# A change to a kernel

A Trainium2 kernel in raw Bass for eight cores. Each change is traced through the code before it is run; then its result is given, and at the end why.

## The inputs

From the reference program:

~~~python
kernel_name = 'mk_prb_d1_jaxref_1024_ba21f0'
def setup_inputs(seed: int = 0):
    np.random.seed(seed)
    _w = jnp.asarray
    def _L0_attn_setup():
        import jax, jax.numpy as jnp
        import numpy as np
        D_MODEL = 1024
        N_HEADS = 16
        HEAD_DIM = D_MODEL // N_HEADS
        ROPE_BASE = 10000.0
        def _rope_tables(T, dtype=jnp.float32):
            half = HEAD_DIM // 2
            inv_freq = 1.0 / ROPE_BASE ** (jnp.arange(0, HEAD_DIM, 2, dtype=jnp.float32) / HEAD_DIM)
            t = jnp.arange(T, dtype=jnp.float32)
            freqs = jnp.einsum('i,j->ij', t, inv_freq)
            return (jnp.cos(freqs).astype(dtype), jnp.sin(freqs).astype(dtype))
        def _apply_rotary(x, cos, sin):
            B, T, H, D = x.shape
            xr = x.reshape(B, T, H, D // 2, 2)
            x0, x1 = (xr[..., 0], xr[..., 1])
            c = cos[None, :, None, :]
            s = sin[None, :, None, :]
            out = jnp.stack([x0 * c - x1 * s, x0 * s + x1 * c], axis=-1)
            return out.reshape(B, T, H, D)
        key = jax.random.key(seed)
        ks = jax.random.split(key, 5)
        x = jax.random.normal(ks[0], (4, 1024, D_MODEL), dtype=jnp.float32)
        init = 1.0 / np.sqrt(D_MODEL)
        Wq = jax.random.uniform(ks[1], (D_MODEL, D_MODEL), jnp.float32, -init, init)
        Wk = jax.random.uniform(ks[2], (D_MODEL, D_MODEL), jnp.float32, -init, init)
        Wv = jax.random.uniform(ks[3], (D_MODEL, D_MODEL), jnp.float32, -init, init)
        Wo = jax.random.uniform(ks[4], (D_MODEL, D_MODEL), jnp.float32, -init, init)
        return {'x': x, 'Wq': Wq, 'Wk': Wk, 'Wv': Wv, 'Wo': Wo}
    _L0_attn_in = _L0_attn_setup()
    def _L0_ffn_setup():
        import jax, jax.numpy as jnp
        import numpy as np
        EMB_DIM = 1024
        HIDDEN = int(2 / 3 * 4 * EMB_DIM)
        NUM_EXPERTS = 8
        TOP_K = 2
        B, S = (4, 1024)
        key = jax.random.key(seed)
        ks = jax.random.split(key, 5)
        sc = 1.0 / np.sqrt(EMB_DIM)
        sh = 1.0 / np.sqrt(HIDDEN)
        return {'x': jax.random.normal(ks[0], (B, S, EMB_DIM), dtype=jnp.float32), 'Wg': jax.random.normal(ks[1], (NUM_EXPERTS, EMB_DIM), dtype=jnp.float32) * sc, 'W1': jax.random.normal(ks[2], (NUM_EXPERTS, HIDDEN, EMB_DIM), dtype=jnp.float32) * sc, 'W2': jax.random.normal(ks[3], (NUM_EXPERTS, HIDDEN, EMB_DIM), dtype=jnp.float32) * sc, 'W3': jax.random.normal(ks[4], (NUM_EXPERTS, EMB_DIM, HIDDEN), dtype=jnp.float32) * sh}
    _L0_ffn_in = _L0_ffn_setup()
    _d = {
        "L0_attn_x": _L0_attn_in["x"],
        "L0_attn_Wq": _L0_attn_in["Wq"],
        "L0_attn_Wk": _L0_attn_in["Wk"],
        "L0_attn_Wv": _L0_attn_in["Wv"],
        "L0_attn_Wo": _L0_attn_in["Wo"],
        "L0_ffn_Wg": _L0_ffn_in["Wg"],
        "L0_ffn_W1": _L0_ffn_in["W1"],
        "L0_ffn_W2": _L0_ffn_in["W2"],
        "L0_ffn_W3": _L0_ffn_in["W3"],
    }
    _x0 = _d["L0_attn_x"]
    _d["L0_attn_x"] = jax.random.normal(jax.random.fold_in(jax.random.key(seed), 1), (8, 2048, 1024), dtype=_x0.dtype)
    del _x0
    return _d
~~~

## The kernel

This version passes the check below. Parts that the changes do not touch are left out, as marked.

~~~python
import contextlib
import numpy as np
import concourse.bacc as bacc
import concourse.bass as bass
import concourse.mybir as mybir
from concourse.bass_utils import run_bass_kernel_spmd
F32 = mybir.dt.float32
BF16 = mybir.dt.bfloat16
I32 = mybir.dt.int32
AF = mybir.ActivationFunctionType
ALU = mybir.AluOpType
AX = mybir.AxisListType
T = 2048
D = 1024
KC = 8
NB = 16
NT = 4
NHP = 8
E = 8
HCH = 22
EPS = 1e-5
SCALE = 0.125
NBLK = 39
SLOTS = NBLK * 128
NPAIR = 20
NGRP = 5
HG = ((0, 6), (6, 12), (12, 17), (17, 22))
NQUAD = 10
NH = 8
NPT = 10
LAG = 2
ONES2 = float(np.array([0x3F803F80], np.uint32).view(np.float32)[0])
AHEAD = 3
ORDER = (1, 3, 6, 9, 12, 15, 14, 13, 11, 10, 8, 7, 5, 4, 2, 0)
NC_LN = 4
NC_MID = 9
NC_HALF = ((0, 0, 1, 1, 1, 2, 1, 2, 1, 2, 1, 1, 1, 1, 0, 0),
           (0, 0, 0, 0, 0, 1, 1, 1, 2, 1, 1, 1, 1, 1, 0, 0))
A_XN = 0
A_QA = 32768
A_KA = 65536
A_V = 98304
A_AO = 131584
A_W = 164352
A_PT = 180736
A_C1 = 190976
A_TMP = 193536
A_KEEP = 211968
A_END = 212800
A_XW = (201216, 205312, 180736, 184832)
A_RES = 188928
A_AOT = 197120
A_XG = 32768
A_W12 = (0, 112640)
A_W3 = ([145408 + c * 8192 for c in range(6)],
        [0, 8192, 16384, 24576, 112640, 120832])
A_SCR = 202752
A_HQ = (194560, 129024, 200704)
A_CMB = 145408
def n_ch(p):
    return (ORDER[p] + 4) // 4 if p < NB else 0
def groups_until(p, h):
    return sum(NH * n_ch(i) for i in range(p)) + h * n_ch(p)
def group_at(g):
    p = sum(groups_until(i, NH) <= g for i in range(NB))
    g -= groups_until(p, 0)
    return p, g // n_ch(p), g % n_ch(p)
def quad_blocks(q):
    return range(q * 4, min(q * 4 + 4, NBLK))
NPAIRS = HCH * NPAIR
NUNIT = 8 * NBLK
CH_HALF = sum(NH * n_ch(q) + 1 for q in range(NB))
GR_HALF = sum(NH * n_ch(q) for q in range(NB))
def build_nc():
# ... lines 75 to 80 left out
    wg_r = dt("wg_r", [128, 64], F32, kind="ExternalInput").ap()
    w12_l = dt("w12_l", [HCH, KC, 128, 2048], F32, kind="ExternalInput").ap()
    w3_l = dt("w3_l", [2, HCH, 128, 4096], F32, kind="ExternalInput").ap()
    ct_in = dt("ct", [128, 512], F32, kind="ExternalInput").ap()
# ... lines 85 to 92 left out
    res_d = dt("res_d", [T, D], F32).ap()
    mr_d = dt("mr_d", [2 * NB, NH, 256], BF16).ap()
    w3_b = dt("w3_b", [2, HCH, 128, 4096], BF16).ap()
    with contextlib.ExitStack() as ctx:
        en = ctx.enter_context
        base = (nc.sbuf_base + 31) // 32 * 32
        en(nc.sbuf_tensor("arena", [128, A_END], mybir.dt.uint8))
        def at(name, shape, dtype, off):
            return nc.alloc_sbuf_tensor_at(name, shape, dtype, offset=base + off)
        xn = at("xn", [128, KC * T], BF16, A_XN)
        xt = [at(f"xt{b}", [128, D], F32, A_QA + b * 4096) for b in range(NB)]
        xnr = at("xnr", [128, NB * D], BF16, A_AO)
# ... lines 105 to 119 left out
        ao = at("ao", [128, NB * D], BF16, A_AO)
        wv = [at(f"wv{k}", [128, 1024], BF16, A_PT + k * 2048 if k < 5 else A_AO + (k - 5) * 2048)
              for k in range(KC)]
        wqk = at("wqk", [128, 8192], BF16, A_W)
        wo = [at(f"wo{i}", [128, D], BF16, A_W + i * 2048) for i in range(NHP)]
# ... lines 125 to 138 left out
        xgr = [at(f"xgr{i}", [128, D], BF16, 112640 + i * 2048) for i in range(8)]
        xgT = at("xgT", [128, KC * SLOTS], BF16, A_XG)
        w12 = [[at(f"w12_{s}_{k}", [128, 2048], BF16, A_W12[s] + k * 4096) for k in range(KC)]
               for s in range(2)]
        sil = [at(f"sil{i}", [128, 256], F32, A_SCR + i * 1024) for i in range(2)]
        hid = [at(f"hid{i}", [128, 256], BF16, A_SCR + 2048 + i * 512) for i in range(4)]
        hst = [at(f"hst{i}", [128, 1024], BF16, A_SCR + 4096 + i * 2048) for i in range(2)]
        w3 = [[at(f"w3_{s}_{c}", [128, 4096], BF16, A_W3[s][c]) for c in range(6)]
              for s in range(2)]
        hq = [at(f"hq{i}", [128, 6 * 512], BF16, A_HQ[i]) for i in range(3)]
        yac = at("yac", [128, NBLK * 512], F32, A_XG)
        ya = [at(f"ya{i}", [128, 512], F32, 135168 + i * 2048) for i in range(2)]
        yb = [at(f"yb{i}", [128, 512], F32, 139264 + i * 2048) for i in range(2)]
        rb = [at(f"rb{i}", [128, 512], F32, (143360, 206848)[i]) for i in range(2)]
        ya2 = [at(f"yat{i}", [128, 512], F32, A_CMB + i * 2048) for i in range(8)]
        yb2 = [at(f"ybt{i}", [128, 512], F32, A_CMB + 16384 + i * 2048) for i in range(8)]
        rb2 = [at(f"rbt{i}", [128, 512], F32, A_CMB + 32768 + i * 2048) for i in range(8)]
        pp = en(nc.psum_tensor("pp", [128, 4096], F32))
        def sem(n):
            return en(nc.semaphore(n))
        c_i128f, c_tri, c_wgr, c_rc = sem("c_i128f"), sem("c_tri"), sem("c_wgr"), sem("c_rc")
        c_ct, c_st, c_i128b = sem("c_ct"), sem("c_st"), sem("c_i128b")
        d_x = [sem(f"d_x{g}") for g in range(4)]
        d_wqk, d_wv = sem("d_wqk"), sem("d_wv")
        d_wo, d_zero, d_scat = sem("d_wo"), sem("d_zero"), sem("d_scat")
        d_xgr = [sem(f"d_xgr{r}") for r in range(8)]
        d_mr, d_mw, d_qz = (sem("d_mr0"), sem("d_mr1")), sem("d_mw"), sem("d_qz")
        d_xw = [sem(f"d_xw{i}") for i in range(4)]
        d_res = (sem("d_res0"), sem("d_res1"))
        d_w12 = (sem("d_w120"), sem("d_w121"))
        d_hst = (sem("d_hst0"), sem("d_hst1"))
        d_w3 = (sem("d_w30"), sem("d_w31"))
        d_hq = [sem(f"d_hq{i}") for i in range(3)]
        d_y = sem("d_y")
        d_cv = [sem(f"d_cv{i}") for i in range(8)]
        d_g = (sem("d_g0"), sem("d_g1"))
        d_g2 = [sem(f"d_g2{i}") for i in range(8)]
        d_rb = (sem("d_rb0"), sem("d_rb1"))
        d_rb2 = [sem(f"d_rb2{i}") for i in range(8)]
        d_out = (sem("d_out0"), sem("d_out1"))
        d_out2 = [sem(f"d_out2{i}") for i in range(8)]
        g_zero, g_ones = sem("g_zero"), sem("g_ones")
        v_step = sem("v_step")
        v_var, v_xn, v_xnf = sem("v_var"), sem("v_xn"), sem("v_xnf")
        v_mask, v_dm, v_rt = sem("v_mask"), sem("v_dm"), sem("v_rt")
        a_sd, a_xnr, a_xn, a_e2 = sem("a_sd"), sem("a_xnr"), sem("a_xn"), sem("a_e2")
        p_xt, p_gate, p_rank = sem("p_xt"), sem("p_gate"), sem("p_rank")
        p_qk, p_qt, p_v, p_s1, p_s2, p_pv = (sem("p_qk"), sem("p_qt"), sem("p_v"), sem("p_s1"),
                                             sem("p_s2"), sem("p_pv"))
        v_rps, v_rp, v_mx, v_nm, v_ao = sem("v_rps"), sem("v_rp"), sem("v_mx"), sem("v_nm"), sem("v_ao")
        a_qt, a_v, a_ex, a_aot = sem("a_qt"), sem("a_v"), sem("a_ex"), sem("a_aot")
        p_xg, a_xg = sem("p_xg"), sem("a_xg")
        p_aot, p_wo, v_wo = sem("p_aot"), sem("p_wo"), sem("v_wo")
        p_h, p_tp, a_sil, a_ev, v_hid = sem("p_h"), sem("p_tp"), sem("a_sil"), sem("a_ev"), sem("v_hid")
        p_y, v_y, v_cmb = sem("p_y"), sem("v_y"), sem("v_cmb")
        block = en(nc.Block())
        xn_kt = xn[:].rearrange("p (k t) -> p k t", k=KC)
        qa_ht = qa[:].rearrange("p (h t) -> p h t", h=NH)
        ka_ht = ka[:].rearrange("p (h t) -> p h t", h=NH)
        va_bh = va[:].rearrange("p (b h c) -> p b h c", b=NB, h=16)
        ao_bh = ao[:].rearrange("p (b h c) -> p b h c", b=NB, h=16)
        xgT_ks = xgT[:].rearrange("p (k t) -> p k t", k=KC)
        yac_jn = yac[:].rearrange("p (j n) -> p j n", j=NBLK)
        gate_ps = pp[:, 3584:3712]
        rank_ps = pp[:, 3840:3976]
        @block.sync
        def _(e):
            def load_hq(n_quad):
                c0, c1 = HG[n_quad // NQUAD % 4]
                q = n_quad % NQUAD
                w = len(quad_blocks(q)) * 128
                hv = hq[n_quad % 3][:].rearrange("p (c t) -> p c t", c=6)
                e.dma_start(hv[:, 0:c1 - c0, 0:w],
                            hid_d[q, :, c0:c1, 0:w]
                            ).then_inc(d_hq[n_quad % 3], 16)
# ... lines 214 to 221 left out
            e.dma_start(snt[:], st_in).then_inc(c_st, 16)
            e.wait_ge(g_zero, 1)
            for j in range(NBLK):
                e.dma_start(xg[j * 128:(j + 1) * 128, :], zt[:]).then_inc(d_zero, 16)
            for half in range(2):
                if half == 1:
                    e.wait_ge(p_s2, GR_HALF)
                    e.dma_start(qa[64:66, :], qa[66:68, :]).then_inc(d_qz, 16)
                    e.wait_ge(p_qt, 2 * NB)
                    e.wait_ge(v_rp, 2 * NB)
                    for b in range(2):
                        e.dma_start(xw[b][:], x_in[b * 128:(b + 1) * 128, :]).then_inc(d_xw[b], 16)
                for p in range(NB):
                    e.wait_ge(v_mx, half * CH_HALF + groups_until(p, NH) + n_ch(p + 1) + p + 1)
                    e.dma_start(mr_d[half * NB + p], mrow[:]).then_inc(d_mw, 16)
                    e.wait_ge(d_mw, 16 * (half * NB + p + 1))
                    if half == 1 and p == 0:
                        e.wait_ge(d_qz, 16)
                    qb = ORDER[p]
                    e.dma_start(qa_ht[64:66, :, qb * 128:(qb + 1) * 128],
                                mr_d[half * NB + p].rearrange("h (r t) -> r h t", r=2)).then_inc(d_mr[p % 2], 16)
            e.wait_ge(p_pv, 2 * GR_HALF)
            e.wait_ge(d_scat, 16 * 2 * NB)
            e.wait_ge(v_ao, 4 * NB)
            for b in range(2, 4):
                e.dma_start(xw[b][:], x_in[b * 128:(b + 1) * 128, :]).then_inc(d_xw[b], 16)
            def load_rows(j):
                if j >= 8:
                    e.wait_ge(p_xg, j - 7)
                e.dma_start(xgr[j % 8][:], xg[j * 128:(j + 1) * 128, :]).then_inc(d_xgr[j % 8], 16)
            for j in range(8):
                load_rows(j)
            for b in range(NB):
                for j in range(8 + b * 2, min(10 + b * 2, NBLK)):
                    load_rows(j)
                e.wait_ge(v_wo, 2 * (b + 1))
                e.dma_start(res_d[b * 128:(b + 1) * 128, :], rs[b % 2][:]).then_inc(d_res[b % 2], 16)
                if b + 4 < NB:
                    e.dma_start(xw[b % 4][:],
                                x_in[(b + 4) * 128:(b + 5) * 128, :]).then_inc(d_xw[b % 4], 16)
            for c in range(HCH):
                for gi in range(NGRP):
                    g = c * NGRP + gi
                    e.wait_ge(a_ev, g + 1)
                    e.dma_start(hid_d[2 * gi:2 * gi + 2, :, c, :].rearrange("q p t -> p q t"),
                                hst[g % 2][:].rearrange("p (q t) -> p q t", q=2)).then_inc(d_hst[g % 2], 16)
                if c == 10:
                    for i in range(2):
                        e.wait_ge(d_hst[i], 16 * (((c + 1) * NGRP + 1 - i) // 2))
                    load_hq(0)
                if c == HCH - 2:
                    e.wait_ge(p_h, NPAIR * (HCH - 1))
                    e.wait_ge(d_cv[1], 16 * (HG[1][1] - HG[1][0]))
                    for cc in range(4):
                        e.dma_start(w3[1][cc][:], w3_b[0, HG[1][0] + cc]).then_inc(d_w3[1], 16)
# ... lines 277 to 284 left out
            for n_quad in range(1, 8 * NQUAD):
# ... lines 286 to 288 left out
                if n_quad >= 3:
                    po = n_quad - 3
                    e.wait_ge(p_y, (po // NQUAD) * NBLK + min((po % NQUAD) * 4 + 4, NBLK))
                load_hq(n_quad)
            for i in range(2):
# ... lines 294 to 297 left out
        def _(e):
            def cast_w3(m):
                h, c = m // HCH, m % HCH
                gh = sum(c >= c1 for _, c1 in HG)
                e.dma_start(w3_b[h, c], w3_l[h, c]).then_inc(d_cv[h * 4 + gh], 16)
# ... lines 303 to 326 left out
            for b in range(NB):
# ... lines 328 to 331 left out
                e.wait_ge(d_scat, 16 * 2 * (b + 1))
                if b >= 3 and b % 2 == 1 and b < 15:
                    cast_w3(m)
                    m += 1
                if b == 2:
                    for k in range(KC):
                        e.dma_start(wv[k][:], wv_l[:, k * 1024:(k + 1) * 1024]).then_inc(d_wv, 16)
            for half in range(2):
                if half == 0:
                    e.wait_ge(p_qk, NB)
                    for i in range(4):
                        e.dma_start(wqk[:, i * 2048:(i + 1) * 2048],
                                    wqk_l[1, :, i * 2048:(i + 1) * 2048]).then_inc(d_wqk, 16)
                else:
                    e.wait_ge(p_s2, GR_HALF)
                    for _ in range(NC_MID):
                        cast_w3(m)
                        m += 1
                    e.wait_ge(p_qk, 2 * NB)
                    e.wait_ge(p_v, NB)
                for p in range(NB):
                    if half == 1 or NC_HALF[half][p] > 0:
                        pm = min(p + 2, NB - 1)
                        e.wait_ge(d_mr[pm % 2], 16 * (half * NB // 2 + pm // 2 + 1))
                    if half == 1 and p == 2:
                        for i in range(NHP):
                            e.dma_start(wo[i][:], wo_r[i]).then_inc(d_wo, 16)
                    if half == 1 and p in (3, 4):
                        for k in range((p - 3) * 4, (p - 2) * 4):
                            e.dma_start(w12[0][k][:], w12_l[0, k]).then_inc(d_w12[0], 16)
                    for _ in range(NC_HALF[half][p]):
                        cast_w3(m)
                        m += 1
            e.wait_ge(p_wo, 2 * NB)
            e.wait_ge(p_xg, NBLK)
            for c in range(1, HCH):
                if c >= 2:
                    e.wait_ge(p_h, NPAIR * (c - 1))
                for k in range(KC):
                    e.dma_start(w12[c % 2][k][:], w12_l[c, k]).then_inc(d_w12[c % 2], 16)
            e.wait_ge(d_y, 16 * NQUAD)
            e.wait_ge(a_ev, HCH * NGRP)
            for i in range(2):
                e.wait_ge(d_hst[i], 16 * HCH * NGRP // 2)
# ... lines 376 to 392 left out
        def _(e):
            e.wait_ge(c_i128f, 16)
            e.wait_ge(c_wgr, 16)
            def gate(b):
                e.wait_ge(v_xnf, b + 1)
                for kc in range(KC):
                    r = e.matmul(pp[:, 3584 + b * 8:3592 + b * 8],
                                 xnf[b % 2][:, kc * 128:(kc + 1) * 128],
                                 wgr[:, kc * 8:(kc + 1) * 8], start=kc == 0, stop=kc == KC - 1)
                r.then_inc(p_gate, 1)
            for b in range(NB):
# ... lines 404 to 406 left out
                o = (b % 2) * 1024
                for kc in range(KC):
                    r = e.transpose(pp[:, o + kc * 128:o + (kc + 1) * 128],
                                    xt[b][:, kc * 128:(kc + 1) * 128], i128f[:])
# ... lines 411 to 429 left out
            def head_transposes(half, b):
                m = half * NB + b
                e.wait_ge(v_rp, m + 1)
                if m > 0:
                    e.wait_ge(a_qt, m)
                for i in range(16):
                    tp = pp[:, (4 + i // 8) * 512:(5 + i // 8) * 512].bitcast(BF16)
                    r = e.transpose(tp[0:64, (i % 8) * 128:(i % 8 + 1) * 128],
                                    qkr[m % 2][:, i * 64:(i + 1) * 64], i128b[:])
                r.then_inc(p_qt, 1)
            def project_qk(half):
                e.wait_ge(d_wqk, 64 * (half + 1))
                for b in range(NB):
                    m = half * NB + b
                    if b >= 2:
                        e.wait_ge(v_rps, m - 1)
                    for n in range(2):
                        o = (m % 2) * 1024 + n * 512
                        for k in range(KC):
                            r = e.matmul(pp[:, o:o + 512],
                                         xn[:, k * T + b * 128:k * T + (b + 1) * 128],
                                         wqk[:, k * 1024 + n * 512:k * 1024 + (n + 1) * 512],
                                         start=k == 0, stop=k == KC - 1)
                    r.then_inc(p_qk, 1)
                    if b > 0:
                        head_transposes(half, b - 1)
                head_transposes(half, NB - 1)
            project_qk(0)
            e.wait_ge(d_wv, 16 * KC)
            e.wait_ge(v_rps, NB)
            for b in range(NB):
                if b >= 2:
                    e.wait_ge(a_v, b - 1)
                for n in range(2):
                    o = (b % 2) * 1024 + n * 512
                    for k in range(KC):
                        r = e.matmul(pp[:, o:o + 512],
                                     xn[:, k * T + b * 128:k * T + (b + 1) * 128],
                                     wv[k][:, n * 512:(n + 1) * 512],
                                     start=k == 0, stop=k == KC - 1)
                r.then_inc(p_v, 1)
            for i in range(NBLK):
                e.reg_load(reg_e[i], tab[0:1, i:i + 1])
            n1 = 0
            n2 = 0
            npv = 0
            e.wait_ge(g_ones, 3)
            e.wait_ge(a_v, NB)
            def scores(p, h, c):
                nonlocal n1
                q = ORDER[p]
                w = min(512, (q + 1) * 128 - c * 512)
                last = c == n_ch(p) - 1
                o = (n1 % 3) * 512
                if n1 >= 3:
                    e.wait_ge(v_mx, n1 - 2)
                r = e.matmul(pp[:, o:o + w], qa_ht[:, h, q * 128:(q + 1) * 128],
                             ka_ht[:, h, c * 512:c * 512 + w], start=True, stop=not last)
                if last:
                    r = e.matmul(pp[:, o + w - 128:o + w], i128b[:], tri[:, 0:128],
                                 start=False, stop=True)
                r.then_inc(p_s1, 1)
                n1 += 1
            def max_rows(half, p):
                nonlocal n1
                o = (n1 % 3) * 512
                e.wait_ge(v_nm, half * NB + p + 1)
                e.wait_ge(v_mx, n1 - 2)
                e.transpose(pp[0:8, o:o + 128], nm[:, (p % 4) * 8:(p % 4) * 8 + 8],
                            i128f[:]).then_inc(p_s1, 1)
                n1 += 1
            def weighted(half, g, p, h, c):
                nonlocal npv
                q = ORDER[p]
                s = (half * NB + p) * 2 + h // 4
                if h % 4 == 0 and c == 0 and s >= 2:
                    e.wait_ge(v_ao, s - 1)
                e.wait_ge(a_ex, g + 1)
                o = (6 + s % 2) * 512 + (h % 4) * 65
                for kb in range(c * 4, min(c * 4 + 4, q + 1)):
                    r = e.matmul(pp[:, o:o + 65], pt[g % NPT][:, (kb - c * 4) * 128:(kb - c * 4 + 1) * 128],
                                 va_bh[:, kb, half * 8 + h, :], start=kb == 0, stop=kb == q)
                r.then_inc(p_pv, 1)
                npv += 1
            def turned(half, p, h, c):
                nonlocal n2
                q = ORDER[p]
                o = (3 + n2 % 3) * 512
                if n2 >= 3:
                    e.wait_ge(a_ex, n2 - 2)
                for kb in range(c * 4, min(c * 4 + 4, q + 1)):
                    oo = o + (kb - c * 4) * 128
                    r = e.matmul(pp[:, oo:oo + 128], ka_ht[:, h, kb * 128:(kb + 1) * 128],
                                 qa_ht[:, h, q * 128:(q + 1) * 128], start=True, stop=kb != q)
                    if kb == q:
                        r = e.matmul(pp[:, oo:oo + 128], i128b[:], tri[:, 128:256],
                                     start=False, stop=True)
                r.then_inc(p_s2, 1)
                n2 += 1
                lag = n2 - 1 - LAG
                if lag >= half * GR_HALF:
                    weighted(half, lag, *group_at(lag - half * GR_HALF))
            for half in range(2):
                if half == 1:
                    e.wait_ge(v_mx, CH_HALF)
                    e.wait_ge(a_ex, GR_HALF)
                    project_qk(1)
                    e.wait_ge(v_rps, 2 * NB)
                    e.wait_ge(d_qz, 16)
                e.wait_ge(a_qt, (half + 1) * NB)
                for i in range(-AHEAD, NB):
                    p = i + AHEAD
                    n_t = n_ch(i) if i >= 0 else 0
                    if i >= 0:
                        e.wait_ge(d_mr[i % 2], 16 * (half * NB // 2 + i // 2 + 1))
                    for h in range(NH):
                        if h == 0 and p == NB:
                            max_rows(half, NB - 1)
                        for c in range(max(n_ch(p), n_t)):
                            if c < n_ch(p):
                                scores(p, h, c)
                                if h == 0 and p > 0 and c == n_ch(p) - 1:
                                    max_rows(half, p - 1)
                            if c < n_t:
                                turned(half, i, h, c)
                for g in range((half + 1) * GR_HALF - LAG, (half + 1) * GR_HALF):
                    weighted(half, g, *group_at(g - half * GR_HALF))
            e.wait_ge(d_wo, 16 * NHP)
            e.wait_ge(v_mx, 2 * CH_HALF)
            def rows_out(b):
                e.wait_ge(a_aot, b + 1)
                if b >= 2:
                    e.wait_ge(v_wo, 2 * (b - 1))
                for n in range(2):
                    o = (b % 2) * 1024 + n * 512
                    for hp in range(NHP):
                        r = e.matmul(pp[:, o:o + 512], aot[b % 2][:, hp * 128:(hp + 1) * 128],
                                     wo[hp][:, n * 512:(n + 1) * 512],
                                     start=hp == 0, stop=hp == NHP - 1)
                    r.then_inc(p_wo, 1)
            def turn_rows(j):
                e.wait_ge(d_xgr[j % 8], 16 * (j // 8 + 1))
                if j >= 2:
                    e.wait_ge(a_xg, j - 1)
                tp = pp[:, (6 + j % 2) * 512:(7 + j % 2) * 512].bitcast(BF16)
                for k in range(KC):
                    r = e.transpose(tp[:, k * 128:(k + 1) * 128], xgr[j % 8][:, k * 128:(k + 1) * 128], i128b[:])
                r.then_inc(p_xg, 1)
            e.wait_ge(a_ex, 2 * GR_HALF)
            for b in range(NB):
                e.wait_ge(v_ao, 4 * NB)
                if b >= 2:
                    e.wait_ge(a_aot, b - 1)
                tp = pp[:, (4 + b % 2) * 512:(5 + b % 2) * 512].bitcast(BF16)
                for hp in range(NHP):
                    r = e.transpose(tp[:, hp * 128:(hp + 1) * 128],
                                    ao[:, b * D + hp * 128:b * D + (hp + 1) * 128], i128b[:])
                r.then_inc(p_aot, 1)
                if b > 0:
                    turn_rows(b * 2 - 2)
                    turn_rows(b * 2 - 1)
                    rows_out(b - 1)
            turn_rows(NB * 2 - 2)
            turn_rows(NB * 2 - 1)
            rows_out(NB - 1)
            for j in range(NB * 2, NBLK):
                turn_rows(j)
            e.wait_ge(v_wo, 2 * NB)
            e.wait_ge(a_aot, NB)
            def transposes(n):
                c, pi = n // NPAIR, n % NPAIR
                g = n // 4
                if pi % 4 == 0 and g >= 2:
                    e.wait_ge(a_ev, g - 1)
                e.wait_ge(v_hid, n + 1)
                tp = pp[:, (4 + g % 2) * 512:(5 + g % 2) * 512].bitcast(BF16)
                for j in range(min(2, NBLK - pi * 2)):
                    o = (pi % 4) * 256 + j * 128
                    r = e.transpose(tp[:, o:o + 128], hid[n % 4][:, j * 128:(j + 1) * 128], i128b[:])
                r.then_inc(p_tp, 1)
            for n in range(NPAIRS):
                c, pi = n // NPAIR, n % NPAIR
                if pi == 0:
                    e.wait_ge(d_w12[c % 2], 16 * KC * (c // 2 + 1))
                if n >= 4:
                    e.wait_ge(v_hid, n - 3)
                for j in range(min(2, NBLK - pi * 2)):
                    i = pi * 2 + j
                    if c == 0:
                        e.wait_ge(a_xg, i + 1)
                    v = e.snap(reg_e[i], min_val=0, max_val=1792)
                    for k in range(KC):
                        e.compute_val(v * 2 + (base + A_W12[c % 2] + k * 4096))
                    po = (n % 4) * 512 + j * 256
                    for k in range(KC):
                        r = e.matmul(pp[:, po:po + 256],
                                     xgT[:, k * SLOTS + i * 128:k * SLOTS + (i + 1) * 128],
                                     w12[c % 2][k][:, bass.ds(v, 256)],
                                     start=k == 0, stop=k == KC - 1)
                r.then_inc(p_h, 1)
                if n >= 2:
# ... lines 631 to 659 left out
        def _(e):
            def rows(b):
                e.wait_ge(v_xn, b + 1)
                e.copy(xnr[:, b * D:(b + 1) * D], xt[b][:]).then_inc(a_xnr, 1)
            def cols(b):
                e.wait_ge(v_xnf, b + 1)
                e.copy(xn_kt[:, :, b * 128:(b + 1) * 128],
                       xnf[b % 2][:].rearrange("p (k t) -> p k t", k=KC)).then_inc(a_xn, 1)
            for g in range(4):
                e.wait_ge(v_var, g + 1)
# ... lines 670 to 678 left out
            e.wait_ge(v_dm, 1)
            e.activation(gts[:, 32:48], gts[:, 48:64], AF.Exp).then_inc(a_e2, 1)
            e.wait_ge(p_xt, NB)
            def head_evicts(half, b):
                m = half * NB + b
                e.wait_ge(p_qt, m + 1)
                tq = pp[0:64, 2048:2560].bitcast(BF16).rearrange("p (h t) -> p h t", h=NH)
                tk = pp[0:64, 2560:3072].bitcast(BF16).rearrange("p (h t) -> p h t", h=NH)
                e.activation(qa_ht[0:64, :, b * 128:(b + 1) * 128], tq, AF.Copy, scale=SCALE)
                e.copy(ka_ht[0:64, :, b * 128:(b + 1) * 128], tk).then_inc(a_qt, 1)
            n2 = 0
            for half in range(2):
                if half == 1:
                    e.wait_ge(p_s2, GR_HALF)
                    e.wait_ge(p_s1, CH_HALF)
                for b in range(NB):
                    head_evicts(half, b)
                if half == 0:
                    for b in range(NB):
                        e.wait_ge(p_v, b + 1)
                        o = (b % 2) * 1024
                        e.copy(va_bh[:, b, :, 0:64],
                               pp[:, o:o + 1024].rearrange("p (h c) -> p h c", h=16)).then_inc(a_v, 1)
                for p in range(NB):
                    for h in range(NH):
                        for c in range(n_ch(p)):
                            w = min(512, (ORDER[p] + 1) * 128 - c * 512)
                            e.wait_ge(p_s2, n2 + 1)
                            if n2 >= NPT:
                                e.wait_ge(p_pv, n2 - NPT + 1)
                            o = (3 + n2 % 3) * 512
                            e.activation(pt[n2 % NPT][:, 0:w], pp[:, o:o + w], AF.Exp).then_inc(a_ex, 1)
                            n2 += 1
            def turned_rows(j):
                e.wait_ge(p_xg, j + 1)
                tp = pp[:, (6 + j % 2) * 512:(7 + j % 2) * 512].bitcast(BF16)
                e.copy(xgT_ks[:, :, j * 128:(j + 1) * 128],
                       tp.rearrange("p (k t) -> p k t", k=KC)).then_inc(a_xg, 1)
            for b in range(NB):
                e.wait_ge(p_aot, b + 1)
                if b >= 2:
                    e.wait_ge(p_wo, 2 * (b - 1))
                tp = pp[:, (4 + b % 2) * 512:(5 + b % 2) * 512].bitcast(BF16)
                e.copy(aot[b % 2][:], tp).then_inc(a_aot, 1)
                if b > 0:
                    turned_rows(b * 2 - 2)
                    turned_rows(b * 2 - 1)
            for j in range(NB * 2 - 2, NBLK):
                turned_rows(j)
            def evict(g):
                w = min(1024, SLOTS - (g % NGRP) * 1024)
                e.wait_ge(p_tp, g * 4 + 4)
                if g >= 2:
                    e.wait_ge(d_hst[g % 2], 16 * (g // 2))
                tp = pp[:, (4 + g % 2) * 512:(5 + g % 2) * 512].bitcast(BF16)
                e.copy(hst[g % 2][:, 0:w], tp[:, 0:w]).then_inc(a_ev, 1)
            e.wait_ge(v_wo, 2 * NB)
            for n in range(NPAIRS):
                w = min(2, NBLK - (n % NPAIR) * 2)
                e.wait_ge(p_h, n + 1)
                if n >= 2:
                    e.wait_ge(v_hid, n - 1)
                hv = pp[:, (n % 4) * 512:(n % 4) * 512 + 512].rearrange("p (j s) -> p j s", j=2)
                e.activation(sil[n % 2][:].rearrange("p (j s) -> p j s", j=2)[:, 0:w, :],
                             hv[:, 0:w, 0:128], AF.Silu).then_inc(a_sil, 1)
                if n % 4 == 1 and n >= 5:
                    evict(n // 4 - 1)
            evict(HCH * NGRP - 1)
            def store_y(h, q):
                blks = quad_blocks(q)
                e.wait_ge(v_y, (h * 4 + 3) * NBLK + blks[-1] + 1)
                e.dma_start(y_d[h][blks[0] * 128:(blks[-1] + 1) * 128, :]
                            .rearrange("(j p) n -> p j n", p=128),
                            yac_jn[:, blks[0]:blks[-1] + 1, :]).then_inc(d_y, 16)
            def load_w3(i, cc):
                h, (c0, c1) = i // 4, HG[i % 4]
                if cc < c1 - c0:
                    e.wait_ge(d_cv[i], 16 * (c1 - c0))
                    e.dma_start(w3[i % 2][cc][:], w3_b[h, c0 + cc]).then_inc(d_w3[i % 2], 16)
            def res_half(tb):
                e.dma_start(rb[tb % 2][:], res_d[tb * 128:(tb + 1) * 128, 0:512]).then_inc(d_rb[tb % 2], 16)
            def out_half(tb):
                e.wait_ge(v_cmb, tb + 1)
                e.dma_start(out[tb * 128:(tb + 1) * 128, 0:512], ya[tb % 2][:]).then_inc(d_out[tb % 2], 16)
# ... lines 763 to 768 left out
            for s in range(1, 7):
# ... lines 770 to 772 left out
                for i in range(NBLK):
                    if i % 5 == 0 and i <= 25:
                        e.wait_ge(p_y, s * NBLK + i)
                        load_w3(s + 1, i // 5)
                    if s == 3 and i % 4 == 3:
                        store_y(0, i // 4)
                    if s in (4, 5) and i >= 13 and (i - 13) * 2 % 7 < 2:
                        tb = (s - 4) * 8 + (i - 13) * 2 // 7
                        out_half(tb)
# ... lines 782 to 797 left out
        def _(e):
            n_step = 0
            def step(r):
                nonlocal n_step
                n_step += 1
                r.then_inc(v_step, 1)
                e.wait_ge(v_step, n_step)
            mv = lnst[:, 0:32].rearrange("p (b s) -> p b s", s=2)
            def stats(g):
                e.wait_ge(d_x[g], 16 * 4)
                for b in range(g * 4, g * 4 + 4):
                    e.bn_stats(bns[:, b * 12:b * 12 + 6], xt[b][:, 0:512])
                    r = e.bn_stats(bns[:, b * 12 + 6:b * 12 + 12], xt[b][:, 512:1024])
                step(r)
                for b in range(g * 4, g * 4 + 4):
                    r = e.bn_aggr(lnst[:, b * 2:b * 2 + 2], bns[:, b * 12:b * 12 + 12])
                step(r)
                e.tensor_scalar(lnst[:, 48 + g * 4:52 + g * 4], mv[:, g * 4:g * 4 + 4, 1], EPS, None,
                                ALU.add).then_inc(v_var, 1)
            def norm(g):
                e.wait_ge(a_sd, g + 1)
                step(e.reciprocal(lnst[:, 64 + g * 4:68 + g * 4], lnst[:, 32 + g * 4:36 + g * 4]))
                step(e.scalar_tensor_tensor(lnst[:, 80 + g * 4:84 + g * 4], mv[:, g * 4:g * 4 + 4, 0],
                                            -1.0, lnst[:, 64 + g * 4:68 + g * 4], ALU.mult, ALU.mult))
                for b in range(g * 4, g * 4 + 4):
                    e.tensor_scalar(xt[b][:], xt[b][:], lnst[:, 64 + b:65 + b], lnst[:, 80 + b:81 + b],
                                    ALU.mult, ALU.add).then_inc(v_xn, 1)
            def gather_cols(b):
                e.wait_ge(p_xt, b + 1)
                if b >= 2:
                    e.wait_ge(p_gate, b - 1)
                    e.wait_ge(a_xn, b - 1)
                o = (b % 2) * 1024
                e.tensor_copy(xnf[b % 2][:], pp[:, o:o + 1024]).then_inc(v_xnf, 1)
# ... lines 832 to 838 left out
            def be(i):
                return rt[i][:, 0:128].rearrange("p (b e) -> p b e", e=8)
            def cb(a):
                return a.unsqueeze(2).to_broadcast([128, NB, 8])
# ... lines 843 to 895 left out
            def rope(half):
                for b in range(NB):
                    m = half * NB + b
                    ps = pp[:, (m % 2) * 1024:(m % 2) * 1024 + 1024]
                    cs = cst[:, b * 32:(b + 1) * 32].unsqueeze(1).to_broadcast([128, 32, 32])
                    sn = snt[:, b * 64:(b + 1) * 64].rearrange("p (s f) -> p s f", s=2)
                    pg = ps.rearrange("p (g s f) -> p g s f", g=16, s=2)
                    tg = t2[:].rearrange("p (g s f) -> p g s f", g=16, s=2)
                    e.wait_ge(p_qk, m + 1)
                    e.tensor_tensor(t1[:].rearrange("p (g f) -> p g f", g=32),
                                    ps.rearrange("p (g f) -> p g f", g=32), cs, ALU.mult)
                    for s in range(2):
                        r = e.tensor_tensor(tg[:, :, s, :], pg[:, :, 1 - s, :],
                                            sn[:, s, :].unsqueeze(1).to_broadcast([128, 16, 32]), ALU.mult)
                    r.then_inc(v_rps, 1)
                    e.wait_ge(v_rps, m + 1)
                    if m >= 2:
                        e.wait_ge(p_qt, m - 1)
                    e.tensor_tensor(qkr[m % 2][:], t1[:], t2[:], ALU.add).then_inc(v_rp, 1)
                    e.wait_ge(v_rp, m + 1)
            n1 = 0
            cm_hc = cmx[:].rearrange("p (s h c) -> p s h c", s=4, h=NH)
            def maxima(p, h):
                nonlocal n1
                for c in range(n_ch(p)):
                    w = min(512, (ORDER[p] + 1) * 128 - c * 512)
                    o = (n1 % 3) * 512
                    e.wait_ge(p_s1, n1 + 1)
                    e.reduce_max(cm_hc[:, p % 4, h, c:c + 1], pp[:, o:o + w], axis=AX.X).then_inc(v_mx, 1)
                    n1 += 1
            def neg_max(p):
                e.wait_ge(v_mx, n1)
                e.reduce_max(nm[:, (p % 4) * 8:(p % 4) * 8 + 8], cm_hc[:, p % 4, :, 0:n_ch(p)],
                             axis=AX.X, negate=True).then_inc(v_nm, 1)
            def max_rows(half, p):
                nonlocal n1
                o = (n1 % 3) * 512
                e.wait_ge(p_s1, n1 + 1)
                if half * NB + p >= 1:
                    e.wait_ge(d_mw, 16 * (half * NB + p))
                step(e.tensor_copy(mrow[0:8, 0:128], pp[0:8, o:o + 128]))
                e.tensor_tensor(mrow[0:8, 128:256], pp[0:8, o:o + 128], mrow[0:8, 0:128],
                                ALU.subtract).then_inc(v_mx, 1)
                n1 += 1
            def attended(half, p, s):
                u = (half * NB + p) * 2 + s
                e.wait_ge(p_pv, half * GR_HALF + groups_until(p, s * 4 + 4))
                o = (6 + u % 2) * 512
                ps = pp[:, o:o + 260].rearrange("p (h c) -> p h c", h=4)
                ri = rinv[:, (u % 2) * 4:(u % 2) * 4 + 4]
                if u >= 2:
                    e.wait_ge(v_ao, u - 1)
                step(e.reciprocal(ri, ps[:, :, 64]))
                e.tensor_tensor(ao_bh[:, ORDER[p], half * 8 + s * 4:half * 8 + s * 4 + 4, :], ps[:, :, 0:64],
                                ri.unsqueeze(2).to_broadcast([128, 4, 64]),
                                ALU.mult).then_inc(v_ao, 1)
            for half in range(2):
                rope(half)
                e.wait_ge(d_scat, 16 * 2 * NB)
                for i in range(-AHEAD, NB):
                    p = i + AHEAD
                    for h in range(NH):
                        if p < NB:
                            maxima(p, h)
                        if h == 0 and 0 < p <= NB:
                            max_rows(half, p - 1)
                        if h == 2 and i > 0:
                            attended(half, i - 1, 1)
                        if h == 6 and i >= 0:
                            attended(half, i, 0)
                    if p < NB:
                        neg_max(p)
                attended(half, NB - 1, 1)
            for b in range(NB):
                e.wait_ge(d_xw[b % 4], 16 * (b // 4 + 1))
                if b >= 2:
                    e.wait_ge(d_res[b % 2], 16 * (b // 2))
                for n in range(2):
                    k = b * 2 + n
                    o = (b % 2) * 1024 + n * 512
                    e.wait_ge(p_wo, k + 1)
# ... lines 977 to 979 left out
            for n in range(NPAIRS):
                w = min(2, NBLK - (n % NPAIR) * 2)
                e.wait_ge(a_sil, n + 1)
                if n >= 4:
# ... lines 984 to 988 left out
            def combine(tb):
                p = tb % 2
                e.wait_ge(d_rb[p], 16 * (tb // 2 + 1))
                e.wait_ge(d_g[p], 32 * (tb // 2 + 1))
                step(e.scalar_tensor_tensor(ya[p][:], ya[p][:], gts[:, tb:tb + 1], rb[p][:],
                                            ALU.mult, ALU.add))
                e.scalar_tensor_tensor(ya[p][:], yb[p][:], gts[:, 16 + tb:17 + tb], ya[p][:],
                                       ALU.mult, ALU.add).then_inc(v_cmb, 1)
            n_cmb = 0
            for s in range(8):
                for i in range(NBLK):
# ... lines 1000 to 1007 left out
                    else:
                        e.wait_ge(v_y, u - NBLK + 1)
                        e.tensor_tensor(yj, yj, pp[:, bank * 512:(bank + 1) * 512],
                                        ALU.add).then_inc(v_y, 1)
                    if s in (4, 5) and i >= 10 and (i - 10) * 2 // 7 > n_cmb - (s - 4) * 8 - 1 and n_cmb < (s - 3) * 8:
                        combine(n_cmb)
                        n_cmb += 1
# ... lines 1015 to 1023 left out
def _moving(w):
    return np.ascontiguousarray(w.T.reshape(8, 128, -1).transpose(1, 0, 2)).reshape(128, -1)
def _pairs_apart(w):
    return w.reshape(16, 32, 2, 1024).transpose(0, 2, 1, 3).reshape(1024, 1024)
def kernel(L0_attn_x, L0_attn_Wq, L0_attn_Wk, L0_attn_Wv, L0_attn_Wo,
# ... lines 1029 to 1044 left out
    HPAD = HCH * 128
# ... lines 1046 to 1070 left out
    rc[:, 0:128] = np.tile(8.0 - np.arange(8), 16)[None, :]
    rc[:, 128:256] = np.tile(128.0 * np.arange(16), 8)[None, :]
# ... lines 1073 to 1085 left out
~~~

## The check

Each version is built for the chip and then run in the instruction-level simulator with its race detector on. The run must end, and the outputs must be finite and agree with the reference within bounds. A version can fail by a data race, a semaphore race, a deadlock, NaN or inf, wrong values, a read of memory that it has not written, or a refusal by the build. The simulator fills memory that was never written with NaN and refuses most reads of bytes that still belong to an earlier tile.

## Change 1, to the kernel above

~~~diff
--- before.py
+++ after.py
@@ -30,12 +30,12 @@
 NPT = 10
 LAG = 2
 ONES2 = float(np.array([0x3F803F80], np.uint32).view(np.float32)[0])
-AHEAD = 3
+AHEAD = (5, 3)
 ORDER = (1, 3, 6, 9, 12, 15, 14, 13, 11, 10, 8, 7, 5, 4, 2, 0)
 NC_LN = 4
-NC_MID = 9
-NC_HALF = ((0, 0, 1, 1, 1, 2, 1, 2, 1, 2, 1, 1, 1, 1, 0, 0),
-           (0, 0, 0, 0, 0, 1, 1, 1, 2, 1, 1, 1, 1, 1, 0, 0))
+NC_MID = 6
+NC_HALF = ((0, 1, 1, 2, 2, 2, 2, 2, 2, 2, 1, 0, 0, 0, 0, 0),
+           (0, 0, 0, 0, 0, 2, 2, 2, 2, 2, 1, 0, 0, 0, 0, 0))
 A_XN = 0
 A_QA = 32768
 A_KA = 65536
@@ -252,8 +252,9 @@
             for j in range(8):
                 load_rows(j)
             for b in range(NB):
-                for j in range(8 + b * 2, min(10 + b * 2, NBLK)):
-                    load_rows(j)
+                for j in range(b * 3 + 2, min(b * 3 + 5, NBLK)):
+                    if j >= 8:
+                        load_rows(j)
                 e.wait_ge(v_wo, 2 * (b + 1))
                 e.dma_start(res_d[b * 128:(b + 1) * 128, :], rs[b % 2][:]).then_inc(d_res[b % 2], 16)
                 if b + 4 < NB:
@@ -455,26 +456,22 @@
                         head_transposes(half, b - 1)
                 head_transposes(half, NB - 1)
             project_qk(0)
-            e.wait_ge(d_wv, 16 * KC)
-            e.wait_ge(v_rps, NB)
-            for b in range(NB):
-                if b >= 2:
-                    e.wait_ge(a_v, b - 1)
-                for n in range(2):
-                    o = (b % 2) * 1024 + n * 512
-                    for k in range(KC):
-                        r = e.matmul(pp[:, o:o + 512],
-                                     xn[:, k * T + b * 128:k * T + (b + 1) * 128],
-                                     wv[k][:, n * 512:(n + 1) * 512],
-                                     start=k == 0, stop=k == KC - 1)
-                r.then_inc(p_v, 1)
             for i in range(NBLK):
                 e.reg_load(reg_e[i], tab[0:1, i:i + 1])
             n1 = 0
             n2 = 0
             npv = 0
             e.wait_ge(g_ones, 3)
-            e.wait_ge(a_v, NB)
+            def project_v(u):
+                b, n = u // 2, u % 2
+                if n == 0 and b >= 2:
+                    e.wait_ge(a_v, b - 1)
+                o = 1536 + (b % 2) * 1024 + n * 512
+                for k in range(KC):
+                    r = e.matmul(pp[:, o:o + 512], xn[:, k * T + b * 128:k * T + (b + 1) * 128],
+                                 wv[k][:, n * 512:(n + 1) * 512], start=k == 0, stop=k == KC - 1)
+                if n == 1:
+                    r.then_inc(p_v, 1)
             def scores(p, h, c):
                 nonlocal n1
                 q = ORDER[p]
@@ -537,9 +534,15 @@
                     e.wait_ge(v_rps, 2 * NB)
                     e.wait_ge(d_qz, 16)
                 e.wait_ge(a_qt, (half + 1) * NB)
-                for i in range(-AHEAD, NB):
-                    p = i + AHEAD
+                n_v = 0
+                for i in range(-AHEAD[half], NB):
+                    p = i + AHEAD[half]
                     n_t = n_ch(i) if i >= 0 else 0
+                    if i == 0 and half == 0:
+                        while n_v < 2 * NB:
+                            project_v(n_v)
+                            n_v += 1
+                        e.wait_ge(a_v, NB)
                     if i >= 0:
                         e.wait_ge(d_mr[i % 2], 16 * (half * NB // 2 + i // 2 + 1))
                     for h in range(NH):
@@ -552,6 +555,11 @@
                                     max_rows(half, p - 1)
                             if c < n_t:
                                 turned(half, i, h, c)
+                            if half == 0 and i < 0 and n1 * 4 // 11 > n_v and n_v < 2 * NB:
+                                if n_v == 0:
+                                    e.wait_ge(d_wv, 16 * KC)
+                                project_v(n_v)
+                                n_v += 1
                 for g in range((half + 1) * GR_HALF - LAG, (half + 1) * GR_HALF):
                     weighted(half, g, *group_at(g - half * GR_HALF))
             e.wait_ge(d_wo, 16 * NHP)
@@ -586,14 +594,11 @@
                                     ao[:, b * D + hp * 128:b * D + (hp + 1) * 128], i128b[:])
                 r.then_inc(p_aot, 1)
                 if b > 0:
-                    turn_rows(b * 2 - 2)
-                    turn_rows(b * 2 - 1)
                     rows_out(b - 1)
-            turn_rows(NB * 2 - 2)
-            turn_rows(NB * 2 - 1)
+                    for j in range(b * 3 - 6, min(b * 3 - 3, NBLK)):
+                        if j >= 0:
+                            turn_rows(j)
             rows_out(NB - 1)
-            for j in range(NB * 2, NBLK):
-                turn_rows(j)
             e.wait_ge(v_wo, 2 * NB)
             e.wait_ge(a_aot, NB)
             def transposes(n):
@@ -696,7 +701,7 @@
                 if half == 0:
                     for b in range(NB):
                         e.wait_ge(p_v, b + 1)
-                        o = (b % 2) * 1024
+                        o = 1536 + (b % 2) * 1024
                         e.copy(va_bh[:, b, :, 0:64],
                                pp[:, o:o + 1024].rearrange("p (h c) -> p h c", h=16)).then_inc(a_v, 1)
                 for p in range(NB):
@@ -720,11 +725,9 @@
                     e.wait_ge(p_wo, 2 * (b - 1))
                 tp = pp[:, (4 + b % 2) * 512:(5 + b % 2) * 512].bitcast(BF16)
                 e.copy(aot[b % 2][:], tp).then_inc(a_aot, 1)
-                if b > 0:
-                    turned_rows(b * 2 - 2)
-                    turned_rows(b * 2 - 1)
-            for j in range(NB * 2 - 2, NBLK):
-                turned_rows(j)
+                for j in range(b * 3 - 6, min(b * 3 - 3, NBLK)):
+                    if j >= 0:
+                        turned_rows(j)
             def evict(g):
                 w = min(1024, SLOTS - (g % NGRP) * 1024)
                 e.wait_ge(p_tp, g * 4 + 4)
@@ -952,8 +955,8 @@
             for half in range(2):
                 rope(half)
                 e.wait_ge(d_scat, 16 * 2 * NB)
-                for i in range(-AHEAD, NB):
-                    p = i + AHEAD
+                for i in range(-AHEAD[half], NB):
+                    p = i + AHEAD[half]
                     for h in range(NH):
                         if p < NB:
                             maxima(p, h)
~~~

### Trace

1. Hunks in order.
 - `AHEAD = (5, 3)`: lead of score blocks over turned blocks, per half. `NC_MID`, `NC_HALF`: counts of `cast_w3` on the gpsimd queue (`d_cv`, `w3_b`).
 - sync: `load_rows` goes to three per `b` (`xgr`, `d_xgr`, `p_xg`).
 - tensor: the V projection becomes `project_v`, at PSUM column 1536 + (b%2)*1024, banks 3-4 and 5-6. The waits `d_wv`, `v_rps` and `a_v` move or go.
 - tensor main loop: uses `AHEAD[half]`, interleaves V, and drains it at `i == 0`.
 - tensor and scalar: `turn_rows` and `turned_rows` go to three per `b`.
 - scalar: the V copy reads from the new column. vector: uses `AHEAD[half]`.

2. Casts. Old `NC_HALF` sums are 15 and 10; with `NC_MID` 9 that is 34. The new sums are 17 and 11; with 6 that is 34. `m` therefore ends where it did. The total and the order of `m` are unchanged, so each `d_cv` total is still reached.

3. Row loads. At `b`, j = 3b+2..3b+4, skipping j < 8. b=2 gives 8,9,10; b=12 gives 38 only; b=13 on gives none. With the first eight, that makes 39. PE at `b` turns 3b-6..3b-4: b=2 gives 0..2, b=14 gives 36..38, b=15 none. ACT has the same range.
 Can they deadlock? Sync at b=5 loads j=19 after `p_xg` 12, that is `turn_rows(11)`, which PE emits at b=5 after `rows_out(4)`. `rows_out(4)` waits `v_wo` 6, which needs `xw` block 2, loaded before this loop. Vector's next blocks need `d_xw` for blocks up to 4, loaded in sync trip 0. PE at b=5 needs `xgr` 9..11, loaded in trips 2 and 3. ACT does `aot` b, then these rows, in PE's order of `p_aot`, `p_wo`, `p_xg`. No cycle.

4. V in PSUM. Even b takes columns 1536..2559 (banks 3, 4), odd b 2560..3583 (banks 5, 6). Scores use `(n1 % 3) * 512`, banks 0-2. Gate and rank start at 3584, bank 7. Is bank 3 still being read by `rope`, now that `e.wait_ge(v_rps, NB)` is gone? `e.wait_ge(a_qt, (half + 1) * NB)` precedes every score and V. `a_qt` 16 follows `p_qt` 16, which follows `v_rp` 16, after the last `rope` reads. That wait also covers the head evictions of banks 4-5. `turned` (banks 3-5) and `weighted` (bank 6 on) come after `e.wait_ge(a_v, NB)` at `i == 0`. Reuse by b waits `a_v` b-1, so the copy of b-2 is done. Each bank's group has its own `start` and no other open group shares the bank. This closes.

5. V in SBUF. `wv0..4` lie in the `pt` bytes 180736..190976; `wv5..7` start at A_AO. ACT writes `pt` only after its 16 V copies, each behind `p_v`. `ao` is written in `attended`, behind `p_pv`, and PE issues `weighted` after all V. The `d_wv` wait precedes project 0: n_v is 0 when `n1 * 4 // 11 > n_v` first holds, at n1 = 3. By the end of p=4, n1 is 8*(1+1+2+3+4) = 88 scores plus 4 maxima rows = 92, and 92*4//11 = 33, so the 32 units can all be spread; the `while` catches any left over. `va` is complete before its first `weighted` read.

6. Loop order at lead 5. At i=-5, p=0. `max_rows(half, p-1)` follows the last chunk of head 0 on PE; vector runs `maxima(p, 0)`, then `max_rows`. At i=11, p=16: PE takes the `p == NB` branch and vector accepts `0 < p <= NB`. For p=17..20, `n_ch` is 0 and both do nothing. n1 agrees on both sides. The `nm` and `cmx` rings of 4 lag by one p: slot p is transposed during p+1, and vector's `max_rows(p)` waits that `p_s1` before `neg_max(p+4)`. Rings close.
 Does vector at h=2 block on `attended(i - 1, 1)`? PE's second `turned` of i emits the last weighted of i-1, by h=1, and its scores need only maxima that vector has already passed. No block.

7. The maxima's way back. Sync, for each p, waits `v_mx`, writes `mr_d`, waits `d_mw`, then issues a DMA into `qa_ht[64:66, ...]` with `.then_inc(d_mr[p % 2], 16)`. It never waits on `d_mr`. PE at i waits `d_mr[i % 2]` for `16 * (half * NB // 2 + i // 2 + 1)`. Question: can the DMA of i+2, on the same semaphore, be in flight when that wait for i stands?

8. With lead 3: the sync threshold for p=2 is groups 32 + n_ch(3) 3 + 3 = 38, which includes `max_rows(2)`. PE issues that at p=3, hence i=0, after the wait on `d_mr[0]` >= 16. So DMA 2 cannot be issued before DMA 0 is fully counted. The two semaphores fit that lead exactly.

9. With lead 5 in half 0: before i=0, PE has issued p=0..4 and `max_rows` 0..3, so `v_mx` can stand at 92. Sync's thresholds are 38 for p=2 and 56+4+4 = 64 for p=3, both reached with no `d_mr` wait by anyone who gates them. DMA 0 and DMA 2 can both be issued on `d_mr[0]` before PE has passed its wait for 16. The same pair arises at i=1 (DMAs 1 and 3, `d_mr[1]`), and in the middle at i=6: `max_rows` 9 is already issued, so DMA 8 can count toward the wait of 64 meant for DMA 6.

10. Does any wait on DMA 0's own count stand before DMA 2? `d_mw` counts the write to `mr_d`, not the load out of it. The drain of V waits `a_v`, which has no link to `d_mr`. The gpsimd waits on `d_mr[pm % 2]` gate only gpsimd's casts, and they have the same fault: at p=1, pm=3, DMA 5 needs `max_rows(5)`, issued at i=1, when PE has waited only `d_mr` of 0 and 1.
 Both DMAs are on the SP queue, but the Trainium skill's DMA page says completion is not FIFO per issuing engine, and that two DMAs in flight sharing a semaphore can satisfy a wait early. The outer dimension here is 2, so by that page's rule k is 2 and each DMA's sequencer posts 14 at once.

11. Weighing. The V interleave, cast counts and row turning close. `d_mr` in half 0 does not: the wait for 16 can be met by increments of two unordered DMAs, and this holds already at i=0. The wait itself is what different increments can meet, so a semaphore race is the likely first report. Half 1 keeps lead 3 and stays sound. Forecast: failure by a semaphore race on `d_mr`.

Verdict before the run: it fails with a semaphore race (chance of passing: 7 in 100).

### Result

The version failed with a semaphore race.

~~~text
SemaphoreRace: PE (I-3020) waits for semaphore $124 d_mr0 >= 16, which can be met by SP (I-287) (incremented it to 16) and also by SP (I-295) (incremented it to 32): on hardware the wait may pass after either.
~~~

## Trying a fix

Steps 8 to 10 found this fault. I-287 is the load of trip 0 and I-295 that of trip 2, both on `d_mr[0]`; PE's I-3020 is the wait for 16 at `i == 0`. Lead 5 allows loads through i+3, so four semaphores are needed, also for gpsimd's waits.

~~~diff
--- before.py
+++ after.py
@@ -163,5 +163,5 @@
         d_wo, d_zero, d_scat = sem("d_wo"), sem("d_zero"), sem("d_scat")
         d_xgr = [sem(f"d_xgr{r}") for r in range(8)]
-        d_mr, d_mw, d_qz = (sem("d_mr0"), sem("d_mr1")), sem("d_mw"), sem("d_qz")
+        d_mr, d_mw, d_qz = [sem(f"d_mr{i}") for i in range(4)], sem("d_mw"), sem("d_qz")
         d_xw = [sem(f"d_xw{i}") for i in range(4)]
         d_res = (sem("d_res0"), sem("d_res1"))
@@ -240,5 +240,5 @@
                     qb = ORDER[p]
                     e.dma_start(qa_ht[64:66, :, qb * 128:(qb + 1) * 128],
-                                mr_d[half * NB + p].rearrange("h (r t) -> r h t", r=2)).then_inc(d_mr[p % 2], 16)
+                                mr_d[half * NB + p].rearrange("h (r t) -> r h t", r=2)).then_inc(d_mr[p % 4], 16)
             e.wait_ge(p_pv, 2 * GR_HALF)
             e.wait_ge(d_scat, 16 * 2 * NB)
@@ -354,5 +354,5 @@
                     if half == 1 or NC_HALF[half][p] > 0:
                         pm = min(p + 2, NB - 1)
-                        e.wait_ge(d_mr[pm % 2], 16 * (half * NB // 2 + pm // 2 + 1))
+                        e.wait_ge(d_mr[pm % 4], 16 * (half * NB // 4 + pm // 4 + 1))
                     if half == 1 and p == 2:
                         for i in range(NHP):
@@ -545,5 +545,5 @@
                         e.wait_ge(a_v, NB)
                     if i >= 0:
-                        e.wait_ge(d_mr[i % 2], 16 * (half * NB // 2 + i // 2 + 1))
+                        e.wait_ge(d_mr[i % 4], 16 * (half * NB // 4 + i // 4 + 1))
                     for h in range(NH):
                         if h == 0 and p == NB:
~~~

Load i+4 needs `max_rows(i+4)`, which PE issues only after its wait for load i, so no foreign increment can meet that wait. For gpsimd's wait, the next load on its semaphore comes after the increments it counted. Each semaphore gains 64 per half, which the new thresholds match. Two more semaphores should fit. The risk is a use of `d_mr` in a left-out line, or a second fault in the interleaved V or row turning; their printed orders close. Chance of passing: 86 in 100.

The patched version passed the check.

The pass confirms four semaphores with both waits rebuilt; the patched version was not run on a chip. The patch cures the fault: PE's wait for load i stands before the issue of `max_rows(i+4)`, so load i+4 cannot meet it. Lead 5, the spread V and the row turning all stay, at the price of two more semaphores. gpsimd's hunk was tested only together with PE's, but its need follows from the counts: each of the four semaphores ends at 128, and gpsimd's old wait at `pm` 15 in half 1 asks `d_mr[1]` for 256.

## Why change 1 failed

A wait is safe from an increment it did not count if that increment is ordered after the wait, or after the increments it did count. With lead 3, PE's wait for load i came before the issue of `max_rows(i+2)`; lead 5 lost that order. Whether a chip would be harmed is not shown: by the Trainium skill's DMA page, partial counts of two loads in flight can add up to 16, but SP's `d_mw` waits stand between these two. That is not run.

The trace in hindsight. Steps 7 to 10 decided it, with step 9 naming the pair on `d_mr[0]`; its 92, 38 and 64 recount correctly.

Step 10's "gate only gpsimd's casts" holds in half 0 only: in half 1 the same waits also stand before the `wo` and `w12` loads, which leaves the verdict as it is.

Step 10's k of 2 and the 14 posted at once rest on the skill's rule for the slowest dimension; no run shows them. The result settles the shared count on PE's wait; the like fault in gpsimd's wait was not reported, though the patched version changes that wait too.

To carry over. When a change lengthens the lead of a producer over a consumer, recount every semaphore ring indexed modulo the old depth, and check for each wait that the next DMA on the same semaphore can be issued only after that wait has passed, or only after the increments that the wait counts have landed. PE's wait is safe in the first way, gpsimd's in the second.
